# A change to a kernel

A Trainium2 kernel in raw Bass. Each change is traced through the code before it is run; then its result is given, and at the end why.

## The inputs

From the reference program:

~~~python
kernel_name = 'mk_macaron_d1_jaxref_r4_a65c74'
~~~

The reference program's inputs, by name, type and shape:

~~~text
L0_attn_x: float32 [8, 1024, 256]
L0_attn_gamma_h: float32 [256]
L0_attn_wq_h: float32 [256, 512]
L0_attn_wkv_h: float32 [256, 1024]
L0_attn_wo_h: float32 [512, 256]
L0_attn_ln_g: float32 [256]
L0_attn_ln_b: float32 [256]
L0_attn_wqkv_l: float32 [256, 1536]
L0_attn_wo_l: float32 [512, 256]
L0_attn_rt_q: float32 [256]
L0_attn_rt_kv: float32 [256]
L0_ffn_router_w: float32 [256, 8]
L0_ffn_router_b: float32 [8]
L0_ffn_W1: float32 [8, 256, 128]
L0_ffn_b1: float32 [8, 128]
L0_ffn_W2: float32 [8, 128, 256]
L0_ffn_b2: float32 [8, 256]
~~~

## The kernel

This version passes the check below. Parts that the changes do not touch are left out, as marked.

~~~python
from contextlib import ExitStack
import numpy as np
import concourse.bass as bass
from concourse import mybir
F32 = mybir.dt.float32
F32R = mybir.dt.float32r
# ... lines 7 to 12 stand in the diff
P = 128
WIN = 64
KEYS = 4 * WIN
HALO = WIN
NSEL = 256
HEADS, DH = 8, 64
HP = HEADS // 2
LN_EPS = 1e-5
NORM_MIN = 1e-12
# ... lines 22 to 27 stand in the diff
    pe, act, dve, pool, sp = nc.tensor, nc.scalar, nc.vector, nc.gpsimd, nc.sync
    ROWS, N, D = x_in.shape
    E, _, FF = w1.shape
    T = N // P
    C = D // P
    INNER = HEADS * DH
    HC = INNER // P
    TG = T // 2
    NG = TG * P
    ST = NSEL // P
    PADDED = N + 2 * HALO
    GROUPS = 2 * ROWS
# ... lines 40 to 44 left out
    with ctx:
        def sem(name):
            return ctx.enter_context(nc.semaphore(name))
        base = -(-nc.sbuf_base // 64) * 64
        top = [base]
        def room(nbytes):
            at_ = top[0]
            top[0] += -(-nbytes // 32) * 32
            assert top[0] <= nc.sbuf_usable_end, (name_of_last[0], top[0], nc.sbuf_usable_end)
            return at_
        name_of_last = [""]
        def at(name, shape, dt, offset):
            return nc.alloc_sbuf_tensor_at(name, shape, dt, offset=offset)
        def sb(name, shape, dt=F32):
            name_of_last[0] = name
            size = int(np.prod(shape[1:])) * {BF16: 2, U8: 1}.get(dt, 4)
            return at(name, shape, dt, room(size))
# ... lines 62 to 81 left out
            stat.append(dict(st=sb(f"st{i}", [P, TG, 6]), mv=sb(f"mv{i}", [P, TG, 2]), vt=tri[:, 0, :], rs=tri[:, 1, :], nm=tri[:, 2, :]))
        rn = sb("rn", [P, 2, TG])
# ... lines 84 to 90 stand in the diff
        l2nd = sb("l2nd", [P, TG, E])
        wt = sb("wt", [P, 2, TG])
# ... lines 93 to 97 left out
        rden = sb("rden", [P, 4, 2])
        x1_off = room(2 * T * D * 4)
# ... lines 100 to 108 stand in the diff
        srow = at("srow", [P, 2, N], F32, srow_off)
        wst_off = x1_off
        n1, n2, n3, n4 = C * E * FF, E * D, C * 3 * INNER, C * E
        w1_st = at("w1_st", [P, C, E, FF], F32, yr_off)
        w2_st = at("w2_st", [P, E, D], F32, yr_off + n1 * 4)
# ... lines 114 to 122 left out
        oT_s = sb("oT_s", [P, HC, P])
        hin_off = room(2 * C * NSEL * 4)
# ... lines 125 to 133 stand in the diff
        xf_off = room(2 * C * 2 * P * 4)
        xf_t = [at(f"xf_t{i}", [P, C, 2 * P], F32, xf_off + i * C * 2 * P * 4) for i in range(2)]
        scj = at("scj", [P, D], F32, xf_off + C * 2 * P * 4)
# ... lines 137 to 139 left out
        b2_s = sb("b2s", [64 + E, D], F32R)
        xb = [sb(f"xb{i}", [P, TG, D]) for i in range(3)]
        gT = sb("gT", [64 + E, TG, P], F32R)
        y_t = sb("y_t", [P, TG, D])
        hf = [sb(f"hf{i}", [P, NG]) for i in range(NH)]
        hl = [sb(f"hl{i}", [P, NG], F32R) for i in range(NH)]
        hh = [sb(f"hh{i}", [P, NG], F32R) for i in range(NH)]
# ... lines 147 to 158 stand in the diff
        s_const, s_small, s_late, s_wld = sem("const"), sem("small_ld"), sem("late_ld"), [sem(f"w_ld{i}") for i in range(5)]
        s_whi, s_wlo, s_wst, s_wback = sem("w_hi"), sem("w_lo"), sem("w_stored"), sem("w_back")
        s_gz = sem("gT_zero")
        s_ld = [sem(f"x_ld{i}") for i in range(3)]
        s_st = [sem(f"x_st{i}") for i in range(3)]
        s_rt, s_ex, s_gTh, s_gT = sem("route"), sem("exp2"), sem("gT_hi"), sem("gT_all")
        s_h, s_ge, s_hl, s_o, s_acc, s_ba = sem("hidden"), sem("gelu"), sem("h_lo"), sem("expert"), sem("acc"), sem("bias_acc")
        s_xhi, s_xlo = sem("xt_hi"), sem("xt_lo")
        s_bn = [sem(f"bn{i}") for i in range(3)]
        s_mv = [sem(f"mv_ready{i}") for i in range(3)]
        s_var = [sem(f"var{i}") for i in range(3)]
        s_rs = [sem(f"rs_ready{i}") for i in range(3)]
        s_rstd = [sem(f"rstd{i}") for i in range(3)]
        s_norm = [sem(f"normed{i}") for i in range(3)]
        s_full = sem("job_full")
        s_qkv, s_srow, s_hin, s_hp = sem("qkv_left"), sem("srow_left"), sem("hin"), sem("hp_left")
        s_ald = [sem(f"a_ld{i}") for i in range(2)]
        s_ast = [sem(f"a_st{i}") for i in range(2)]
        s_rn, s_xlf, s_xll, s_halo = sem("rn_step"), sem("xl_f"), sem("xl_lo"), sem("halo")
        s_dot, s_yr = sem("dot"), sem("yr")
        s_sim, s_nm, s_soft, s_tp, s_pt, s_pv = sem("sim"), sem("nmax_ready"), sem("soft"), sem("probT_p"), sem("probT_s"), sem("pv")
# ... lines 180 to 186 stand in the diff
            return own + nxt
        def ffn_first(k):
            return [("T", k, 0), ("T", k, 1), ("lg", k, 0)]
        def items_of(b, a):
            if a < LEAD:
                return None
            if a < A_SLOTS:
                i = a - LEAD
                return (40 * (b - 1) + 32 + i, 10 * (b - 1) + 8 + i // HP, i % HP) if b > 0 else None
            i = a - A_SLOTS
# ... lines 197 to 203 stand in the diff
            if u < 0:
                return None
            it = items_of(u // SLOTS, u % SLOTS)
            return None if it is None else it[0]
        def attn_jobs(b, a):
            jobs = []
# ... lines 210 to 214 left out
            if b < ROWS:
                if a < LEAD:
                    jobs += [("qkv", b, i) for i in range(4 * a, 4 * a + 4)]
                elif a < A_SLOTS:
                    i = 16 + a - LEAD
                    jobs += [("qkv", b, i)] + ([("qkv", b, 24)] if a == A_SLOTS - 1 else [])
                    if a < LEAD + 4:
                        jobs += [("srow", b, a - LEAD)]
                if s == 26:
                    jobs += [("ga", b, 0)]
                if s in (28, 29):
# ... lines 226 to 231 stand in the diff
            return jobs
        def tile_at(j):
            if not 0 <= j < 40 * ROWS:
# ... lines 235 to 237 left out
        def heavy_tile(n):
            return n % 10 >= T
        def row_jobs0():
            return [("zt", 0, i) for i in range(4)]
        job_no = {}
        for k in range(GROUPS):
            for job in (ffn_first(0) if k == 0 else []):
                job_no[job] = len(job_no)
            for s in range(10):
                for job in ffn_jobs(k, s, GROUPS - 1):
                    job_no[job] = len(job_no)
        for job in row_jobs0():
            job_no[job] = len(job_no)
        for b_, a_ in slots():
# ... lines 252 to 259 stand in the diff
        def jbank(job):
            return 6 + job_no[job] % 2
        job_in_order = list(job_no)
# ... lines 263 to 290 left out
        def rank_count(b, r, t, half):
            n = 1
            for rr in range(2):
                for tt in range(T):
                    n += (tt > 0) + (tt < T - 1)
                    if (rr, tt, 0) == (r, t, half):
                        return b * NRK + n
                    n += 2
# ... lines 299 to 317 stand in the diff
                sp.wait_ge(s_ba, 2 * (k + 1))
                sp.dma_start(half(x1_v if k < GROUPS else out_v, k), xb[k % 3][:, :, :]).then_inc(s_st[k % 3], 16)
            ffn_load(0)
            sp.dma_start(rw_st[:, :, :], router_w.rearrange("(c p) n -> p c n", p=P)).then_inc(s_wld[0], 16)
            sp.dma_start(w1_st[:, 0, :, :], w1.rearrange("e (c p) f -> p c e f", p=P)[:, 0]).then_inc(s_wld[1], 16)
            sp.dma_start(w1_st[:, 1, :, :], w1.rearrange("e (c p) f -> p c e f", p=P)[:, 1]).then_inc(s_wld[2], 16)
            sp.dma_start(w2_st[:, :, :], w2.rearrange("e p n -> p e n")).then_inc(s_wld[3], 16)
            ffn_load(1)
            sp.dma_start(wqkv_st[:, :, :], wqkv.rearrange("(c p) n -> p c n", p=P)).then_inc(s_wld[4], 16)
            ffn_load(2)
            sp.dma_start(wqh_s[:, :, :], wq_h.rearrange("(c p) n -> p c n", p=P)).then_inc(s_late, 16)
            sp.dma_start(wkvh_s[:, :, :], wkv_h.rearrange("(c p) n -> p c n", p=P)).then_inc(s_late, 16)
            sp.dma_start(wol_s[:, :, :], wo_l.rearrange("(c p) n -> p c n", p=P)).then_inc(s_late, 16)
            sp.dma_start(woh_s[:, :, :], wo_h.rearrange("(c p) n -> p c n", p=P)).then_inc(s_late, 16)
            sp.wait_ge(s_wlo, 6)
            for n in range(2):
                sp.dma_start(w1_d[n], w1_s[n][:, :, :, :].rearrange("p c e f -> p (c e f)").bitcast(F32)).then_inc(s_wst, 16)
                sp.dma_start(w2_d[n], w2_s[n][:, :, :].rearrange("p e n -> p (e n)").bitcast(F32)).then_inc(s_wst, 16)
            sp.dma_start(b2_d, b2_s[:, :].bitcast(F32)).then_inc(s_wst, 16)
            for k in range(GROUPS):
# ... lines 338 to 340 left out
                if k in (1, 3):
                    attn_load(k // 2, x1_v)
            def selected_load(b, r):
                sp.wait_ge(s_sct[r], 16 * T * (b + 1))
                if r == 0 and b > 0:
# ... lines 346 to 357 stand in the diff
                    for n in range(2):
# ... lines 359 to 371 stand in the diff
                sp.wait_ge(s_ast[i], 16 * (ROWS // 2))
            for k in range(GROUPS, 2 * GROUPS):
# ... lines 374 to 376 left out
            for i in range(3):
                sp.wait_ge(s_st[i], 16 * ((2 * GROUPS - 1 - i) // 3 + 1))
        def attn_load(b, x1_v):
            for k in (2 * b, 2 * b + 1):
                sp.wait_ge(s_st[k % 3], 16 * (k // 3 + 1))
            if b >= 2:
                sp.wait_ge(s_ast[b % 2], 16 * (b // 2))
            else:
                sp.wait_ge(s_wlo, 7)
            sp.dma_start(x1[b % 2][:, :, :], x1_v[b]).then_inc(s_ald[b % 2], 16)
        def pe_program():
# ... lines 388 to 391 left out
            def claim(job):
                if job_no[job] >= 2:
                    pe.wait_ge(*left(job_in_order[job_no[job] - 2]))
                return jbank(job)
            def ffn_turn(k, pr):
                pe.wait_ge(s_norm[0], 2 * k + pr + 1)
                tb = claim(("T", k, pr))
                tp = view(tb, "p (c n) -> p c n", c=C)
                for j in range(2):
                    for c in range(C):
                        ins = pe.transpose(tp[:, c, j * P:(j + 1) * P], y_t[:, 2 * pr + j, c * P:(c + 1) * P], ident[:, :])
                ins.then_inc(s_full)
            def ffn_logits(k):
                pe.wait_ge(s_xlo, 2 * k + 2)
                tb = claim(("lg", k, 0))
                lgp = bank[tb][:, 0:TG * 2 * E].rearrange("p (t w e) -> p t w e", w=2, e=E)
                for j in range(TG):
                    col = HALO + (k % 2) * NG + j * P
                    for c in range(C):
                        for n in range(2):
                            ins = pe.matmul(lgp[:, j, :, :], xt[n][:, c, col:col + P], rw_s[:, c, :, :],
                                            start=(c == 0 and n == 0), stop=(c == C - 1 and n == 1))
                ins.then_inc(s_full)
            def ffn_gates(k):
# ... lines 416 to 419 left out
                ins.then_inc(s_full)
            def ffn_bias(k, pr):
# ... lines 422 to 425 left out
                ins.then_inc(s_full)
# ... lines 427 to 500 left out
            def heavy_project(b, i):
# ... lines 502 to 517 left out
                ins.then_inc(s_full)
# ... lines 519 to 551 left out
            def values(j):
# ... lines 553 to 563 left out
                ins.then_inc(s_pv)
            def out_proj(n):
# ... lines 566 to 572 left out
                ins.then_inc(s_full)
            def job(kind, x, i):
# ... lines 575 to 578 left out
                elif kind == "ga":
                    gather(x, i)
                elif kind == "hp":
# ... lines 582 to 587 stand in the diff
            pe.wait_ge(s_wlo, 1)
            for pr in range(2):
                ffn_turn(0, pr)
            ffn_logits(0)
            pe.wait_ge(s_wlo, 6)
# ... lines 593 to 596 left out
            for b, a in slots():
# ... lines 598 to 607 left out
                    job(*what)
                if item_back(b, a, 4) is not None:
# ... lines 610 to 618 stand in the diff
        def act_program():
            def split(dst, src, ld, zero=False):
                act.wait_ge(*ld)
                act.activation(dst, src, ACT.Copy).then_inc(s_whi)
# ... lines 623 to 630 stand in the diff
                    ins = act.activation(y_t[:, q, :], xb[k % 3][:, q, :], ACT.Identity, bias=stat[0]["nm"][:, q:q + 1], scale=stat[0]["rs"][:, q:q + 1])
                ins.then_inc(s_norm[0])
            def ffn_hi(k, pr):
                job = ("T", k, pr)
                act.wait_ge(s_full, job_no[job] + 1)
                if k % GROUPS >= 2:
                    act.wait_ge(s_h, E * (k - 1))
                col = HALO + (k % 2) * NG + pr * 2 * P
                act.activation(xt[0][:, :, col:col + 2 * P], view(jbank(job), "p (c n) -> p c n", c=C), ACT.Copy).then_inc(s_xhi)
            def ffn_gates(k):
                job = ("gt", k, 0)
                act.wait_ge(s_full, job_no[job] + 1)
                if k % GROUPS > 0:
                    act.wait_ge(s_full, job_no["bias", k - 1, 1] + 1)
                gp = view(jbank(job), "p (t n) -> p t n", t=TG)[0:E]
                act.activation(gT[0:E, :, :], gp, ACT.Copy)
                act.activation(gT[64:64 + E, :, :], gp, ACT.Copy).then_inc(s_gTh)
            def ffn_gelu(i):
# ... lines 649 to 654 stand in the diff
                for s in range(10):
# ... lines 656 to 664 left out
            def attn_y(p):
# ... lines 666 to 668 left out
                if b > 0:
                    act.wait_ge(s_yr, T * b)
# ... lines 671 to 675 left out
            def attn_z(p):
# ... lines 677 to 679 left out
                if b > 0:
                    act.wait_ge(s_full, job_no["zt", b - 1, 3] + 1)
# ... lines 682 to 686 left out
            def attn_yr(b, t):
                if t == 0:
                    act.wait_ge(s_dot, 2 * T * (b + 1))
                    act.wait_ge(s_rn, 5 * 2 * (b + 1))
# ... lines 691 to 700 stand in the diff
                if kind == "zt":
# ... lines 702 to 708 left out
                    for c in range(C):
                        act.activation(xt[0][:, c, col:col + 2 * P], tp[:, c, :], ACT.Identity, bias=lnb_s[:, c:c + 1], scale=lng_s[:, c:c + 1])
                        ins = act.activation(xf_t[i % 2][:, c, :], tp[:, c, :], ACT.Identity, bias=lnb_s[:, c:c + 1], scale=lng_s[:, c:c + 1])
                    ins.then_inc(s_xlf)
                elif kind == "qkv":
                    if x == 0 and i == 0:
# ... lines 715 to 721 stand in the diff
                            ins = act.activation(qT[:, ch, g * NG:(g + 1) * NG], pv[:, :], ACT.Copy, scale=DH ** -0.5)
                        else:
                            ins = act.activation(kT[:, ch, HALO + g * NG:HALO + (g + 1) * NG], pv[:, :], ACT.Copy)
                    else:
                        if i == 16 and x > 0:
                            act.wait_ge(s_pv, 40 * x - 8)
                        ins = act.activation(V[:, i - 16, :], pv[:, :], ACT.Copy)
                    ins.then_inc(s_qkv)
                elif kind == "srow":
                    if x > 0 and i == 0:
                        act.wait_ge(s_rk, NRK * x)
                    act.activation(srow[:, i // 2, (i % 2) * 512:(i % 2 + 1) * 512], pv[:, :], ACT.Copy).then_inc(s_srow)
                elif kind == "ga":
                    if x > 0:
                        act.wait_ge(s_full, job_no["hp", x - 1, 5] + 1)
# ... lines 737 to 739 left out
                elif kind == "hp":
                    if i < 4:
                        dst = hq if i < 2 else hk
# ... lines 743 to 753 stand in the diff
                if j >= 4:
# ... lines 755 to 764 left out
            def turned(j):
                act.wait_ge(s_tp, j + 1)
                if j >= 2:
                    act.wait_ge(s_pv, j - 1)
                act.activation(probT[j % 2][:, :, :], view(3 + j % 2, "p (a n) -> p a n", a=4), ACT.Copy).then_inc(s_pt)
            def values_left(n):
                act.wait_ge(s_pv, 40 * (n // 10) + 4 * (n % 10) + HP)
                if n >= 1:
                    act.wait_ge(s_full, job_no["op", n - 1, 0] + 1)
                act.activation(oT_s[:, :, :], view(5, "p (c n) -> p c n", c=HC), ACT.Copy).then_inc(s_oT)
# ... lines 775 to 778 left out
            act.dma_start(lng_s[:, :], ln_g.rearrange("(c p) -> p c", p=P), allow_slow_non_contiguous=True).then_inc(s_small, 16)
# ... lines 780 to 788 stand in the diff
            ffn_hi(0, 0)
            ffn_hi(0, 1)
# ... lines 791 to 793 left out
            act.wait_ge(s_const, CONST)
            for at_ in (0, 32):
                act.activation(b2_s[at_:at_ + E, :], b2_st[:, :], ACT.Copy).then_inc(s_whi)
# ... lines 797 to 807 left out
            for b, a in slots():
# ... lines 809 to 818 left out
                    evac(*what)
# ... lines 820 to 825 stand in the diff
                if b + 1 < ROWS:
                    if s in (8, 10):
# ... lines 828 to 837 stand in the diff
            def stats(i, n, tiles):
# ... lines 839 to 849 left out
                    ins = dve.bn_aggr(stat[i]["mv"][:, j, :], stat[i]["st"][:, j, :])
# ... lines 851 to 858 stand in the diff
                dve.wait_ge(s_xhi, 2 * k + pr + 1)
                col = HALO + (k % 2) * NG + pr * 2 * P
                ins = dve.tensor_tensor(xt[1][:, :, col:col + 2 * P], view(jbank(job), "p (c n) -> p c n", c=C),
                                        xt[0][:, :, col:col + 2 * P].bitcast(F32), ALU.subtract)
                ins.then_inc(s_xlo)
            def ffn_route(k):
                n = NR * k
                job = ("lg", k, 0)
                lgp = bank[jbank(job)][:, 0:TG * 2 * E].rearrange("p (t w e) -> p t w e", w=2, e=E)
                dve.wait_ge(s_full, job_no[job] + 1)
                dve.tensor_tensor(lg[:, :, :], lgp[:, :, 0, :], rb_s[:, :].unsqueeze(1).broadcast_to([P, TG, E]), ALU.add).then_inc(s_rt)
                dve.wait_ge(s_rt, n + 1)
                dve.tensor_tensor(lg[:, :, :], lgp[:, :, 1, :], lg[:, :, :], ALU.add).then_inc(s_rt)
                dve.wait_ge(s_rt, n + 2)
                dve.tensor_reduce(lmax[:, :], lg[:, :, :], AX_X, ALU.max).then_inc(s_rt)
                by_j = lg[:, :, :].unsqueeze(2).broadcast_to([P, TG, E, E])
                by_e = lg[:, :, :].unsqueeze(3).broadcast_to([P, TG, E, E])
                dve.tensor_tensor(cmp_g[:, :, :, :], by_j, by_e, ALU.is_gt).then_inc(s_rt)
                dve.tensor_tensor(cmp_e[:, :, :, :], by_j, by_e, ALU.is_equal).then_inc(s_rt)
                dve.wait_ge(s_rt, n + 5)
                dve.tensor_tensor(cmp_e[:, :, :, :], cmp_e[:, :, :, :], lower_e[:, :, :].unsqueeze(1).broadcast_to([P, TG, E, E]), ALU.mult).then_inc(s_rt)
                dve.wait_ge(s_rt, n + 6)
                dve.tensor_tensor(cmp_g[:, :, :, :], cmp_g[:, :, :, :], cmp_e[:, :, :, :], ALU.add).then_inc(s_rt)
                dve.wait_ge(s_rt, n + 7)
                dve.tensor_reduce(lrank[:, :, :], cmp_g[:, :, :, :], AX_X, ALU.add).then_inc(s_rt)
                dve.wait_ge(s_rt, n + 8)
                dve.scalar_tensor_tensor(out=l2nd[:, :, :], in0=lrank[:, :, :], scalar=1.0, in1=lg[:, :, :], op0=ALU.is_equal, op1=ALU.mult).then_inc(s_rt)
                dve.wait_ge(s_rt, n + 9)
                dve.tensor_reduce(t2nd[:, :], l2nd[:, :, :], AX_X, ALU.add).then_inc(s_rt)
                dve.wait_ge(s_rt, n + 10)
                dve.tensor_tensor(t2nd[:, :], t2nd[:, :], lmax[:, :], ALU.subtract).then_inc(s_rt)
            def ffn_gate(k):
                n = NR * k
                dve.wait_ge(s_ex, k + 1)
                dve.tensor_scalar(wt[:, 0, :], t2nd[:, :], 1.0, 2.0, ALU.add, ALU.mult).then_inc(s_rt)
                dve.wait_ge(s_rt, n + 12)
                dve.reciprocal(wt[:, 0, :], wt[:, 0, :]).then_inc(s_rt)
                dve.wait_ge(s_rt, n + 13)
                dve.tensor_tensor(wt[:, 1, :], t2nd[:, :], wt[:, 0, :], ALU.mult).then_inc(s_rt)
                dve.wait_ge(s_rt, n + 14)
                w_of = [wt[:, i, :].unsqueeze(2).broadcast_to([P, TG, E]) for i in range(2)]
                dve.scalar_tensor_tensor(out=place_1[:, :, :], in0=lrank[:, :, :], scalar=1.0, in1=w_of[1], op0=ALU.is_equal, op1=ALU.mult).then_inc(s_rt)
                g = gate[:, k % 2, :, :]
                dve.scalar_tensor_tensor(out=g, in0=lrank[:, :, :], scalar=0.0, in1=w_of[0], op0=ALU.is_equal, op1=ALU.mult).then_inc(s_rt)
                dve.wait_ge(s_rt, n + 16)
                dve.tensor_tensor(g, g, place_1[:, :, :], ALU.add).then_inc(s_rt)
# ... lines 905 to 909 left out
            def ffn_acc(k, e):
# ... lines 911 to 913 left out
                for t in range(TG):
# ... lines 915 to 922 left out
                    dve.scalar_tensor_tensor(out=x, in0=bank[ob][:, (t % 2) * D:(t % 2 + 1) * D], scalar=gate[:, k % 2, t, e:e + 1], in1=x,
                                             op0=ALU.mult, op1=ALU.add).then_inc(s_acc)
# ... lines 925 to 948 left out
            def split(dst, src, hi, n):
                dve.wait_ge(s_whi, n)
                dve.tensor_tensor(dst, src, hi.bitcast(F32), ALU.subtract).then_inc(s_wlo)
# ... lines 952 to 959 left out
            def dots(b, t):
                dve.wait_ge(s_norm[1], 2 * b + t // TG + 1)
                if t == 0 and b > 0:
                    dve.wait_ge(s_full, job_no["srow", b - 1, 3] + 1)
# ... lines 964 to 966 left out
                for r in range(2):
# ... lines 968 to 970 left out
                    dve.tensor_tensor_reduce(scj[:, :], y_row[:, t, :], rt_s[:, r, :], 1.0, 0.0, ALU.mult, ALU.add, scol[:, r, t:t + 1]).then_inc(s_dot)
            def rank_piece(b, i):
# ... lines 973 to 986 left out
                if half == 0:
# ... lines 988 to 991 left out
                    if t > 0:
                        dve.tensor_scalar(jk[:, 0:t * P], srow[:, r, 0:t * P], s, 0.0, ALU.is_gt, ALU.add, accum_out=k4[:, 0:1]).then_inc(s_rk)
                    if t < T - 1:
                        dve.tensor_scalar(jk[:, t * P:N - P], srow[:, r, (t + 1) * P:N], s, 0.0, ALU.is_ge, ALU.add, accum_out=k4[:, 1:2]).then_inc(s_rk)
                else:
# ... lines 997 to 1000 left out
                    if t == T - 1:
                        dve.wait_ge(s_rk, rank_count(b, r, t, 1))
# ... lines 1003 to 1011 stand in the diff
                if j >= 4:
# ... lines 1013 to 1024 left out
            def reciprocals(j):
                dve.wait_ge(s_soft, 2 * (j + 1))
                if j >= 4:
                    dve.wait_ge(s_pn, j - 3)
# ... lines 1029 to 1034 stand in the diff
                    dve.wait_ge(s_full, job_no[job] + 1)
                    dve.tensor_tensor(x1[b % 2][:, t, :], pv[:, 0:D], x1[b % 2][:, t, :], ALU.add).then_inc(s_x2)
            dve.wait_ge(s_const, CONST)
            ffn_stats(0)
# ... lines 1039 to 1056 left out
            for b, a in slots():
# ... lines 1058 to 1060 left out
                if b < ROWS and a < LEAD:
                    dots(b, 2 * a)
                    dots(b, 2 * a + 1)
                for what in attn_jobs(b, a):
# ... lines 1065 to 1085 stand in the diff
            def rstd(i, n, after):
                t = stat[i]
                pool.wait_ge(s_mv[i], n + 1)
                if n > 0:
                    pool.wait_ge(s_norm[i], after)
                    pool.wait_ge(s_rstd[i], n)
                pool.tensor_scalar(t["vt"][:, :], t["mv"][:, :, 1], LN_EPS, None, ALU.add).then_inc(s_var[i])
                pool.tensor_scalar(t["nm"][:, :], t["mv"][:, :, 0], -1.0, None, ALU.mult).then_inc(s_var[i])
                pool.wait_ge(s_var[i], 2 * n + 1)
                pool.tensor_tensor(t["rs"][:, :], t["vt"][:, :], minus_half[:, :], ALU.pow).then_inc(s_rs[i])
                pool.wait_ge(s_rs[i], n + 1)
                pool.wait_ge(s_var[i], 2 * n + 2)
                pool.tensor_tensor(t["nm"][:, :], t["nm"][:, :], t["rs"][:, :], ALU.mult).then_inc(s_rstd[i])
            def row_norm(p):
# ... lines 1100 to 1102 left out
                if b > 0:
                    pool.wait_ge(s_yr, T * b)
                pool.tensor_tensor(n, mv[:, :, 0], mv[:, :, 0], ALU.mult).then_inc(s_rn)
                pool.wait_ge(s_rn, 5 * p + 1)
                pool.tensor_tensor(n, n, mv[:, :, 1], ALU.add).then_inc(s_rn)
                pool.wait_ge(s_rn, 5 * p + 2)
                pool.tensor_scalar(n, n, float(D), NORM_MIN ** 2, ALU.mult, ALU.max).then_inc(s_rn)
# ... lines 1110 to 1112 left out
                pool.tensor_scalar(n, n, float(D) ** 0.5, None, ALU.mult).then_inc(s_rn)
            def exp2nd(k):
                pool.wait_ge(s_rt, NR * k + 11)
                pool.tensor_tensor(t2nd[:, :], euler[:, :], t2nd[:, :], ALU.pow).then_inc(s_ex)
# ... lines 1117 to 1131 left out
            def scatter(b, r, t):
                pool.wait_ge(s_place, 2 * b + r + 1)
# ... lines 1134 to 1148 stand in the diff
            n = 0
            pool.memset(gT[:].bitcast(F32), 0.0).then_inc(s_const)
            pool.memset(b2_s[:].bitcast(F32), 0.0).then_inc(s_const)
            pool.memset(ident[:], 0.0).then_inc(s_const)
            pool.memset(later[:], 0.0).then_inc(s_const)
            pool.memset(not_later[:], 1.0).then_inc(s_const)
            pool.memset(lower_e[:], 1.0).then_inc(s_const)
            pool.memset(minus_half, -0.5).then_inc(s_const)
            pool.memset(euler, float(np.e)).then_inc(s_const)
            pool.memset(mask[:], 0.0).then_inc(s_const)
# ... lines 1159 to 1176 stand in the diff
            exp2nd(0)
            for k in range(GROUPS):
                ffn_group(k, GROUPS - 1)
                if k in (12, 13):
                    rstd(1, k - 12, k - 12)
                if k in (14, 15):
                    rstd(2, k - 14, 2 * (k - 14))
# ... lines 1184 to 1189 stand in the diff
                pool.wait_ge(s_st[i], 16 * ((GROUPS - 1 - i) // 3 + 1))
            pool.wait_ge(s_wst, 16 * 5)
            pool.memset(kT[:, :, 0:HALO], 0.0).then_inc(s_halo)
            pool.memset(kT[:, :, HALO + N:PADDED], 0.0).then_inc(s_halo)
            for b, a in slots():
# ... lines 1195 to 1200 stand in the diff
                    if 27 <= s < 32:
                        scatter(b, 1, s - 27)
# ... lines 1203 to 1205 left out
                if b + 1 < ROWS:
                    if s in (7, 9):
                        rstd(1, 2 * (b + 1) + (s - 7) // 2, 2 * (b + 1) + (s - 7) // 2)
                    if s in (14, 20):
                        p = 2 * (b + 1) + (s - 14) // 6
                        rstd(2, p, 2 * p)
# ... lines 1212 to 1227 stand in the diff
        pool_program()
        sp_program()
# ... lines 1230 to 1247 left out
~~~

## The check

Each version is built for the chip and then run in the instruction-level simulator with its race detector on. The run must end, and the outputs must be finite and agree with the reference within bounds. A version can fail by a data race, a semaphore race, a deadlock, NaN or inf, wrong values, a read of memory that it has not written, or a refusal by the build. The simulator fills memory that was never written with NaN and refuses most reads of bytes that still belong to an earlier tile. The race detector takes semaphore waits and drains, with what follows from them, as order. Queue order serves between TensorE's matmuls and transposes, except in the row-tile case below; on another engine it does not order a compute instruction's write after an earlier compute instruction's read, whatever the distance. It also counts as data races, when nothing orders them, two engines on one PSUM bank and 32-partition quadrant, reads included; two matmuls from different row tiles of one tiling mode into one bank and quadrant; and two Pool instructions in which different Q7 cores both read or both write the same 16 partitions, the cores being counted from each operand's start partition. A wait on an engine's compute instruction covers its earlier compute instructions. Most reads of SBUF or PSUM bytes last written under another tensor's name are refused, padding included.

## Change 1, to the kernel above

~~~diff
--- before.py
+++ after.py
@@ -7,6 +7,7 @@
 BF16 = mybir.dt.bfloat16
 U8 = mybir.dt.uint8
 U32 = mybir.dt.uint32
+I32 = mybir.dt.int32
 ALU = mybir.AluOpType
 ACT = mybir.ActivationFunctionType
 AX_X = mybir.AxisListType.X
@@ -22,6 +23,7 @@
 MASKED = -1e30
 LEAD, B_SLOTS = 4, 32
 A_SLOTS = LEAD + 8
+HADD = 10
 SLOTS = A_SLOTS + B_SLOTS
 def build(nc, x_in, gamma_h, wq_h, wkv_h, wo_h, ln_g, ln_b, wqkv, wo_l, rt_q, rt_kv,
           router_w, router_b, w1, b1, w2, b2, out):
@@ -84,7 +86,9 @@
         scol = sb("scol", [P, 2, T])
         rank4 = sb("rank4", [P, 2, T, 4])
         rank = sb("rank", [P, 2, T])
-        place = sb("place", [P, ROWS, 3, T], U32)
+        place = sb("place", [P, ROWS, 2, T], U32)
+        token = sb("token", [P, ROWS, ST], U32)
+        token_i = sb("token_i", [P, T], I32)
         lg = sb("lg", [P, TG, E])
         lmax = sb("lmax", [P, TG])
         lrank = sb("lrank", [P, TG, E])
@@ -100,9 +104,9 @@
         x1 = [at(f"x1_{i}", [P, T, D], F32, x1_off + i * T * D * 4) for i in range(2)]
         xt_off = room(2 * C * PADDED * 4)
         xt = (at("xt_hi", [P, C, PADDED], F32R, xt_off), at("xt_lo", [P, C, PADDED], F32R, xt_off + C * PADDED * 4))
-        yr_off = room(2 * T * D * 4)
-        yr = at("yr", [P, T, D], F32, yr_off)
-        z_row = at("z_row", [P, T, D], F32, yr_off + T * D * 4)
+        yr_off = room(T * (2 * D + 1) * 4)
+        yr = at("yr", [P, T, D + 1], F32, yr_off)
+        z_row = at("z_row", [P, T, D], F32, yr_off + T * (D + 1) * 4)
         y_off = room(T * D * 4)
         y_row = at("y_row", [P, T, D], F32, y_off)
         srow_off = room(2 * N * 4)
@@ -125,9 +129,10 @@
         hin = [at(f"hin{r}", [P, C, NSEL], F32, hin_off + r * C * NSEL * 4) for r in range(2)]
         hq = sb("hq", [P, HC, NSEL])
         hk = sb("hk", [P, HC, NSEL])
-        hv_off = room(ST * INNER * 4)
+        hrow_size = -(-ST * (D + 1) * 4 // 32) * 32
+        hv_off = room(max(ST * INNER * 4, 2 * hrow_size))
         hv = at("hv", [P, ST, INNER], F32, hv_off)
-        hrow = [at(f"hrow{r}", [P, ST, D], F32, hv_off + r * ST * D * 4) for r in range(2)]
+        hrow = [at(f"hrow{r}", [P, ST, D + 1], F32, hv_off + r * hrow_size) for r in range(2)]
         junk = sb("junk", [P, 2, N - P], U8)
         sjunk = sb("sjunk", [P, 2, D], U8)
         ho = sb("ho", [P, ST, D])
@@ -147,12 +152,11 @@
         cmp_g = sb("cmp_g", [P, TG, E, E], BF16)
         cmp_e = sb("cmp_e", [P, TG, E, E], BF16)
         x1_d = nc.dram_tensor("x1_d", [ROWS, N, D], F32, kind="Internal").ap()
-        x2_d = nc.dram_tensor("x2_d", [ROWS, N, D], F32, kind="Internal").ap()
+        x2_d = [nc.dram_tensor(f"x2_d{b}", [N, D], F32, kind="Internal").ap() for b in range(ROWS)]
         w1_d = nc.dram_tensor("w1_d", [2, P, n1], F32, kind="Internal").ap()
         w2_d = nc.dram_tensor("w2_d", [2, P, n2], F32, kind="Internal").ap()
         b2_d = nc.dram_tensor("b2_d", [64 + E, D], F32, kind="Internal").ap()
-        hs_d = [nc.dram_tensor(f"hs_d{r}", [N, D], F32, kind="Internal").ap() for r in range(2)]
-        ho_d = [nc.dram_tensor(f"ho_d{b}", [NSEL + 1, D], F32, kind="Internal").ap() for b in range(ROWS)]
+        hs_d = [nc.dram_tensor(f"hs_d{r}", [N, D + 1], F32, kind="Internal").ap() for r in range(2)]
         bank = [ctx.enter_context(nc.psum_tensor(f"bank{i}", [P, 512], F32)) for i in range(8)]
         def view(i, pattern, **kw):
             return bank[i][:, :].rearrange(pattern, **kw)
@@ -180,7 +184,7 @@
         s_rden, s_pn, s_oT, s_x2, s_ho = sem("rden_ready"), sem("prob_normed"), sem("oT_ready"), sem("x2"), sem("ho_ready")
         s_rk, s_place = sem("rank_step"), sem("place")
         s_sct, s_hld = [sem(f"scattered{r}") for r in range(2)], [sem(f"hrow_ld{r}") for r in range(2)]
-        s_hst, s_zero, s_hadd = sem("ho_stored"), sem("zero_rows"), [sem(f"heavy_added{i}") for i in range(3)]
+        s_tok, s_num, s_hadd = sem("token"), sem("token_numbers"), sem("heavy_added")
         def ffn_jobs(k, s, last):
             nxt = [] if k == last else [("T", k + 1, 0)] if s == 4 else [("T", k + 1, 1)] if s == 5 else [("lg", k + 1, 0)] if s == 8 else []
             own = [("gt", k, 0)] if s == 2 else [("bias", k, s - 6)] if s in (6, 7) else []
@@ -197,7 +201,7 @@
             return (40 * b + i, 10 * b + i // HP, i % HP) if b < ROWS else None
         def slots():
             for b in range(ROWS + 1):
-                for a in range(SLOTS if b < ROWS else A_SLOTS + 8):
+                for a in range(SLOTS if b < ROWS else A_SLOTS + 16):
                     yield b, a
         def item_back(b, a, back):
             u = SLOTS * b + a - back
@@ -226,6 +230,10 @@
                     jobs += [("hp", b, s - 28)]
                 if b + 1 < ROWS and 24 <= s < 28:
                     jobs += [("zt", b + 1, s - 24)]
+            if b == ROWS and a in (LEAD + 4, LEAD + 5):
+                jobs += [("T", GROUPS, a - LEAD - 4)]
+            if b == ROWS and a == LEAD + 7:
+                jobs += [("lg", GROUPS, 0)]
             j = item_back(b, a, 6)
             if j is not None and j % HP == HP - 1:
                 jobs += [("op", tile_at(j)[0], 0)]
@@ -252,8 +260,6 @@
             for job in attn_jobs(b_, a_):
                 job_no[job] = len(job_no)
         for k in range(GROUPS, 2 * GROUPS):
-            for job in (ffn_first(GROUPS) if k == GROUPS else []):
-                job_no[job] = len(job_no)
             for s in range(10):
                 for job in ffn_jobs(k, s, 2 * GROUPS - 1):
                     job_no[job] = len(job_no)
@@ -299,19 +305,19 @@
                     if (rr, tt, 1) == (r, t, half):
                         return b * NRK + n
                 n += 1
-        def heavy_adds(k):
-            return len(range(k, GROUPS - 1, -3))
-        CONST = 17
+        CONST = 18
         def sp_program():
             x_v = x_in.rearrange("b (t p) d -> b p t d", p=P)
             out_v = out.rearrange("b (t p) d -> b p t d", p=P)
             x1_v = x1_d.rearrange("b (t p) d -> b p t d", p=P)
-            x2_v = x2_d.rearrange("b (t p) d -> b p t d", p=P)
+            x2_v = [x.rearrange("(t p) d -> p t d", p=P) for x in x2_d]
             def half(v, k):
-                return v[k % GROUPS // 2, :, (k % 2) * TG:(k % 2 + 1) * TG, :]
+                return v[k % GROUPS // 2][:, (k % 2) * TG:(k % 2 + 1) * TG, :]
             def ffn_load(k):
                 if k >= 3:
                     sp.wait_ge(s_st[k % 3], 16 * (k // 3))
+                if k >= GROUPS:
+                    sp.wait_ge(s_hadd, 16 * ST * (k % GROUPS // 2 + 1))
                 sp.dma_start(xb[k % 3][:, :, :], half(x_v if k < GROUPS else x2_v, k)).then_inc(s_ld[k % 3], 16)
             def ffn_store(k):
                 sp.wait_ge(s_acc, 4 * E * (k + 1))
@@ -346,12 +352,6 @@
                     sp.wait_ge(s_pv, 40 * b)
                 sp.dma_start(hrow[r][:, :, :], hs_d[r][0:NSEL, :].rearrange("(s p) d -> p s d", p=P)).then_inc(s_hld[r], 16)
             for b in range(ROWS + 1):
-                if b > 0:
-                    selected_load(b - 1, 1)
-                    sp.wait_ge(s_x2, T * b)
-                    sp.dma_start(x2_v[b - 1], x1[(b - 1) % 2][:, :, :]).then_inc(s_ast[(b - 1) % 2], 16)
-                    if b + 1 < ROWS:
-                        attn_load(b + 1, x1_v)
                 if b == ROWS:
                     sp.wait_ge(s_pv, 40 * (ROWS - 1) + 32)
                     sp.wait_ge(s_wst, 16 * 5)
@@ -359,13 +359,14 @@
                         sp.dma_start(w1_s[n][:, :, :, :].rearrange("p c e f -> p (c e f)").bitcast(F32), w1_d[n]).then_inc(s_wback, 16)
                         sp.dma_start(w2_s[n][:, :, :].rearrange("p e n -> p (e n)").bitcast(F32), w2_d[n]).then_inc(s_wback, 16)
                     sp.dma_start(b2_s[:, :].bitcast(F32), b2_d).then_inc(s_wback, 16)
-                    sp.wait_ge(s_ast[0], 16)
-                    sp.wait_ge(s_ast[1], 16)
                     for k in range(GROUPS, GROUPS + 3):
                         ffn_load(k)
                 if b > 0:
-                    sp.wait_ge(s_ho, ST * b)
-                    sp.dma_start(ho_d[b - 1][0:NSEL, :].rearrange("(s p) d -> p s d", p=P), ho[:, :, :]).then_inc(s_hst, 16)
+                    selected_load(b - 1, 1)
+                    sp.wait_ge(s_x2, T * b)
+                    sp.dma_start(x2_v[b - 1], x1[(b - 1) % 2][:, :, :]).then_inc(s_ast[(b - 1) % 2], 16)
+                    if b + 1 < ROWS:
+                        attn_load(b + 1, x1_v)
                 if b < ROWS:
                     selected_load(b, 0)
             for i in range(2):
@@ -582,6 +583,10 @@
                     heavy_project(x, i)
                 elif kind == "zt":
                     z_turn(x, i)
+                elif kind == "T":
+                    ffn_turn(x, i)
+                elif kind == "lg":
+                    ffn_logits(x)
                 else:
                     out_proj(x)
             pe.wait_ge(s_const, CONST)
@@ -610,9 +615,6 @@
                     values(item_back(b, a, 4))
                 for what in todo[3:]:
                     job(*what)
-            for pr in range(2):
-                ffn_turn(GROUPS, pr)
-            ffn_logits(GROUPS)
             pe.wait_ge(s_wback, 16 * 5)
             for k in range(GROUPS, 2 * GROUPS):
                 ffn_group(k, 2 * GROUPS - 1)
@@ -623,8 +625,6 @@
             def ffn_norm(k, pr):
                 act.wait_ge(s_rstd[0], k + 1)
                 act.wait_ge(s_ld[k % 3], 16 * (k // 3 + 1))
-                if k >= GROUPS:
-                    act.wait_ge(s_hadd[k % 3], 16 * TG * heavy_adds(k))
                 if k != 0 and k != GROUPS:
                     act.wait_ge(s_full, job_no["T", k - 1, pr] + 1)
                 for q in (2 * pr, 2 * pr + 1):
@@ -649,6 +649,8 @@
                 act.wait_ge(s_h, i + 1)
                 if i >= NH:
                     act.wait_ge(s_o, 2 * (i - NH) + 2)
+                if i == E * GROUPS:
+                    act.wait_ge(s_full, job_no["op", 10 * ROWS - 1, 0] + 1)
                 act.activation(hf[i % NH][:, :], bank[i % 2][:, :], ACT.Gelu, bias=b1_s[:, i % E:i % E + 1])
                 act.activation(hh[i % NH][:, :], bank[i % 2][:, :], ACT.Gelu, bias=b1_s[:, i % E:i % E + 1]).then_inc(s_ge)
             def ffn_group(k, last):
@@ -691,10 +693,13 @@
                     if b > 0:
                         for r in range(2):
                             act.wait_ge(s_sct[r], 16 * T * b)
-                act.activation(yr[:, t, :], y_row[:, t, :], ACT.Copy, scale=rn[:, t // TG, t % TG:t % TG + 1]).then_inc(s_yr)
+                act.activation(yr[:, t, 0:D], y_row[:, t, :], ACT.Copy, scale=rn[:, t // TG, t % TG:t % TG + 1]).then_inc(s_yr)
             def evac(kind, x, i):
                 job = (kind, x, i)
-                if kind == "op" and not heavy_tile(x):
+                if kind == "op" and not heavy_tile(x) or kind == "lg":
+                    return
+                if kind == "T":
+                    ffn_hi(x, i)
                     return
                 act.wait_ge(s_full, job_no[job] + 1)
                 pv = bank[jbank(job)]
@@ -715,7 +720,6 @@
                         for n in range(3):
                             act.wait_ge(s_st[n], 16 * ((GROUPS - 1 - n) // 3 + 1))
                         act.wait_ge(s_wst, 16 * 5)
-                        act.wait_ge(s_zero, 16 * ROWS)
                     if i < 16:
                         g, kk, ch = i // 8, i // 4 % 2, i % 4
                         if kk == 0:
@@ -743,11 +747,13 @@
                         act.activation(dst[:, 2 * (i % 2):2 * (i % 2) + 2, :], view(jbank(job), "p (j n) -> p j n", j=2), ACT.Copy,
                                        scale=DH ** -0.5 if i < 2 else 1.0).then_inc(s_hp)
                     else:
+                        if i == 4:
+                            act.wait_ge(s_tok, x + 1)
                         act.activation(hv[:, i - 4, :], pv[:, :], ACT.Copy).then_inc(s_hp)
                 else:
                     n = x % 10 - T
                     if n == 0 and x >= 10:
-                        act.wait_ge(s_hst, 16 * (x // 10))
+                        act.wait_ge(s_hadd, 16 * ST * (x // 10))
                     act.activation(ho[:, n, :], pv[:, 0:D], ACT.Copy).then_inc(s_ho)
             def exps(b, a):
                 j, n, hp = items_of(b, a)
@@ -780,9 +786,6 @@
             act.dma_start(lnb_s[:, :], ln_b.rearrange("(c p) -> p c", p=P), allow_slow_non_contiguous=True).then_inc(s_small, 16)
             act.dma_start(rt_s[:, 0, :], rt_q.rearrange("(a n) -> a n", a=1).broadcast_to([P, D]), allow_slow_non_contiguous=True).then_inc(s_small, 16)
             act.dma_start(rt_s[:, 1, :], rt_kv.rearrange("(a n) -> a n", a=1).broadcast_to([P, D]), allow_slow_non_contiguous=True).then_inc(s_small, 16)
-            act.wait_ge(s_const, CONST)
-            for b in range(ROWS):
-                act.dma_start(ho_d[b][NSEL:NSEL + 1, :], b2_s[E:E + 1, :].bitcast(F32)).then_inc(s_zero, 16)
             ffn_norm(0, 0)
             ffn_norm(0, 1)
             split(rw_s[:, :, 0, :], rw_st[:, :, :], (s_wld[0], 16))
@@ -820,6 +823,8 @@
                 j = item_back(b, a, 4)
                 if j is not None and j % HP == HP - 1:
                     values_left(tile_at(j)[0])
+                if b == ROWS and a in (LEAD + 3, LEAD + 4):
+                    ffn_norm(GROUPS, a - LEAD - 3)
                 s = a - A_SLOTS
                 if b < ROWS and LEAD <= a < A_SLOTS:
                     attn_yr(b, a - LEAD)
@@ -828,10 +833,6 @@
                         attn_y(2 * (b + 1) + (s - 8) // 2)
                     if s in (16, 22):
                         attn_z(2 * (b + 1) + (s - 16) // 6)
-            ffn_norm(GROUPS, 0)
-            ffn_norm(GROUPS, 1)
-            ffn_hi(GROUPS, 0)
-            ffn_hi(GROUPS, 1)
             for k in range(GROUPS, 2 * GROUPS):
                 ffn_group(k, 2 * GROUPS - 1)
         def dve_program():
@@ -851,8 +852,6 @@
                 ins.then_inc(s_mv[i])
             def ffn_stats(k):
                 dve.wait_ge(s_ld[k % 3], 16 * (k // 3 + 1))
-                if k >= GROUPS:
-                    dve.wait_ge(s_hadd[k % 3], 16 * TG * heavy_adds(k))
                 stats(0, k, [xb[k % 3][:, j, :] for j in range(TG)])
             def ffn_lo(k, pr):
                 job = ("T", k, pr)
@@ -1003,9 +1002,10 @@
                         dve.tensor_reduce(rank[:, r, :], rank4[:, r, :, :], AX_X, ALU.add).then_inc(s_rk)
             def places(b, r):
                 dve.wait_ge(s_rk, rank_count(b, r, T - 1, 1) + 1)
-                if r == 0:
-                    dve.tensor_scalar(place[:, b, 2, :], rank[:, r, :], float(NSEL), None, ALU.min)
                 dve.tensor_copy(place[:, b, r, :], rank[:, r, :]).then_inc(s_place)
+            def tokens(b):
+                dve.wait_ge(s_hld[0], 16 * (b + 1))
+                dve.tensor_copy(token[:, b, :], hrow[0][:, :, D]).then_inc(s_tok)
             def maxima(b, a):
                 j, n, hp = items_of(b, a)
                 t = n % 10
@@ -1029,6 +1029,12 @@
                 dve.reciprocal(rden[:, j % 4, :], den[:, j % 4, :]).then_inc(s_rden)
             def evac(kind, x, i):
                 job = (kind, x, i)
+                if kind == "T":
+                    ffn_lo(x, i)
+                    return
+                if kind == "lg":
+                    ffn_route(x)
+                    return
                 pv = bank[jbank(job)]
                 if kind == "op" and not heavy_tile(x):
                     b, t = divmod(x, 10)
@@ -1065,21 +1071,22 @@
                     evac(*what)
                 if item_back(b, a, 1) is not None:
                     reciprocals(item_back(b, a, 1))
+                if b == ROWS and a == LEAD + 1:
+                    ffn_stats(GROUPS)
+                if b == ROWS and a == LEAD + 9:
+                    ffn_gate(GROUPS)
                 if b < ROWS:
                     for i in rank_pieces(s):
                         rank_piece(b, i)
                     if s in (10, 26):
                         places(b, (s - 10) // 16)
+                    if s == 27:
+                        tokens(b)
                 if b + 1 < ROWS:
                     if s in (6, 8):
                         attn_stats1(2 * (b + 1) + (s - 6) // 2)
                     if s in (12, 17):
                         attn_stats2(2 * (b + 1) + (s - 12) // 5)
-            ffn_stats(GROUPS)
-            ffn_lo(GROUPS, 0)
-            ffn_lo(GROUPS, 1)
-            ffn_route(GROUPS)
-            ffn_gate(GROUPS)
             for k in range(GROUPS, 2 * GROUPS):
                 ffn_group(k, 2 * GROUPS - 1)
         def pool_program():
@@ -1134,15 +1141,16 @@
                 pool.wait_ge(s_yr, T * b + t + 1)
                 if b > 0:
                     pool.wait_ge(s_hld[r], 16 * b)
+                if b + t + r == 0:
+                    pool.wait_ge(s_num, 1)
                 pool.indirect_dma_start(hs_d[r], bass.IndirectOffsetOnAxis(place[:, b, r, t:t + 1], 0), yr[:, t, :], None).then_inc(s_sct[r], 16)
-            def heavy_add(k):
-                b = k % GROUPS // 2
-                pool.wait_ge(s_ld[k % 3], 16 * (k // 3 + 1))
-                pool.wait_ge(s_hst, 16 * (b + 1))
-                pool.wait_ge(s_zero, 16 * ROWS)
-                for t in range(TG):
-                    pool.indirect_dma_start(xb[k % 3][:, t, :], None, ho_d[b], bass.IndirectOffsetOnAxis(place[:, b, 2, k % 2 * TG + t:k % 2 * TG + t + 1], 0),
-                                            compute_op=ALU.add).then_inc(s_hadd[k % 3], 16)
+            def heavy_add(b, kk):
+                pool.wait_ge(s_ho, ST * (b + 1))
+                pool.wait_ge(s_tok, b + 1)
+                pool.wait_ge(s_ast[b % 2], 16 * (b // 2 + 1))
+                if b + kk > 0:
+                    pool.wait_ge(s_hadd, 16 * (ST * b + kk))
+                pool.indirect_dma_start(x2_d[b], bass.IndirectOffsetOnAxis(token[:, b, kk:kk + 1], 0), ho[:, kk, :], None, compute_op=ALU.add).then_inc(s_hadd, 16)
             def prob_norm(j):
                 pool.wait_ge(s_rden, j + 1)
                 pool.tensor_tensor(prob[j % NP][:, :, :], prob[j % NP][:, :, :], rden[:, j % 4, :].unsqueeze(2).broadcast_to([P, 2, KEYS]), ALU.mult).then_inc(s_pn)
@@ -1159,18 +1167,19 @@
             for part in xt:
                 pool.memset(part[:, :, 0:HALO].bitcast(F32), 0.0)
                 pool.memset(part[:, :, HALO + N:PADDED].bitcast(F32), 0.0)
-            pool.wait_ge(s_const, 9)
+            pool.iota(token_i[:, :], pattern=[[P, T]], base=0, channel_multiplier=1).then_inc(s_const)
+            pool.wait_ge(s_const, 10)
             pool.affine_select(out=ident[:, :], in_=ident[:, :], compare_op=ALU.not_equal, fill=1.0, base=0, pattern=[[-1, P]], channel_multiplier=1).then_inc(s_const)
             pool.affine_select(out=later[:, :], in_=later[:, :], compare_op=ALU.is_ge, fill=1.0, base=0, pattern=[[-1, P]], channel_multiplier=1).then_inc(s_const)
             pool.affine_select(out=not_later[:, :], in_=not_later[:, :], compare_op=ALU.is_ge, fill=0.0, base=0, pattern=[[-1, P]], channel_multiplier=1).then_inc(s_const)
             pool.affine_select(out=lower_e[:, :, :], in_=lower_e[:, :, :], compare_op=ALU.is_ge, fill=0.0, base=-1, pattern=[[1, E], [-1, E]], channel_multiplier=0).then_inc(s_const)
-            pool.wait_ge(s_const, 13)
+            pool.wait_ge(s_const, 14)
             pool.memset(mask[0:WIN, :, 3 * WIN:KEYS], MASKED).then_inc(s_const)
-            pool.wait_ge(s_const, 14)
+            pool.wait_ge(s_const, 15)
             pool.memset(mask[0:WIN, 0, 0:WIN], MASKED).then_inc(s_const)
-            pool.wait_ge(s_const, 15)
+            pool.wait_ge(s_const, 16)
             pool.memset(mask[WIN:P, :, 0:WIN], MASKED).then_inc(s_const)
-            pool.wait_ge(s_const, 16)
+            pool.wait_ge(s_const, 17)
             pool.memset(mask[WIN:P, 2, 3 * WIN:KEYS], MASKED).then_inc(s_const)
             pool.wait_ge(s_const, CONST)
             rstd(0, 0, 0)
@@ -1184,6 +1193,8 @@
                     row_norm(k - 14)
             for i in range(4):
                 xl_lo(0, i)
+            pool.wait_ge(s_wlo, 6)
+            pool.tensor_copy(yr[:, :, D], token_i[:, :]).then_inc(s_num)
             pool.wait_ge(s_o, 2 * E * GROUPS)
             pool.wait_ge(s_full, job_no["bias", GROUPS - 1, 1] + 1)
             for i in range(3):
@@ -1195,6 +1206,15 @@
                 s = a - A_SLOTS
                 if item_back(b, a, 1) is not None:
                     prob_norm(item_back(b, a, 1))
+                if b > 0 and s in (HADD, HADD + 3):
+                    heavy_add(b - 1, (s - HADD) // 3)
+                if b == ROWS and a == LEAD:
+                    pool.wait_ge(s_pv, 40 * (ROWS - 1) + 32)
+                    pool.memset(gT[:].bitcast(F32), 0.0).then_inc(s_gz)
+                if b == ROWS and a == LEAD + 2:
+                    rstd(0, GROUPS, 2 * GROUPS)
+                if b == ROWS and a == LEAD + 8:
+                    exp2nd(GROUPS)
                 if b < ROWS:
                     if 15 <= s < 23:
                         scatter(b, 0, s - 15)
@@ -1212,16 +1232,8 @@
                         row_norm(p)
                     if 24 <= s < 28:
                         xl_lo(b + 1, s - 24)
-            pool.wait_ge(s_pv, 40 * (ROWS - 1) + 32)
-            pool.memset(gT[:].bitcast(F32), 0.0).then_inc(s_gz)
-            for k in range(GROUPS, GROUPS + 3):
-                heavy_add(k)
-            rstd(0, GROUPS, 2 * GROUPS)
-            exp2nd(GROUPS)
             for k in range(GROUPS, 2 * GROUPS):
                 ffn_group(k, 2 * GROUPS - 1)
-                if k + 3 < 2 * GROUPS:
-                    heavy_add(k + 3)
         pe_program()
         act_program()
         dve_program()
~~~

### Trace

1. Hunks in order.
- I32 and HADD = 10 added. `place` loses its third plane. `token` (U32) and `token_i` (I32) are new.
- `yr` becomes [P, T, D+1] and `z_row` shifts. `hrow` becomes [P, ST, D+1] inside an enlarged `hv_off` room.
- `x2_d` is one tensor per row, `hs_d` has D+1 columns, and `ho_d` is gone.
- `s_tok`, `s_num` and a single `s_hadd` replace `s_hst`, `s_zero` and the list.
- Slots of the last pass run to A_SLOTS + 16. The first T and lg jobs of group GROUPS move into `attn_jobs`. CONST = 18.
- SP: `ffn_load` waits on `s_hadd`. The `b == ROWS` block (weights back, three loads) moves in front of `selected_load(b - 1, 1)` and the x2 store.
- PE, ACT, DVE and Pool: first second-FFN steps move into the slots. The gelu gets a wait on the last "op". `tokens` is new, and `heavy_add` scatters with accumulate into `x2_d`.

2. Constants. Nine memsets plus the iota give 10, four affine_selects give 14, and four mask memsets give 18 = CONST. The intermediate waits 14, 15, 16, 17 match.

3. Sizes. The 512-column srow pieces give N = 1024, T = 8. Two D blocks per bank give D = 256, C = 2, ST = 2. The `yr` part is 8·257·4 = 8224 bytes, a multiple of 32. The room is 8·513·4 = 16416, which is what `yr` and `z_row` need. `hrow_size` is 2056 rounded to 2080, and two make 4160 against 4096 for `hv`, so the max holds both.

4. Who writes column D of `yr` before the scatter reads it? `pool.tensor_copy(yr[:, :, D], token_i[:, :]).then_inc(s_num)`, after `s_wlo` 6, since `w1_st` and `w2_st` lie there. Scatter(0,0,0) waits `s_num` 1. Later copies write only `yr[:, t, 0:D]`, so the column survives under its own name. Int32 to F32 of at most 1023 is exact.

5. `tokens(b)` reads `hrow[0]` after `s_hld[0]`. Can `hv` overwrite it first? `hv[:, 1]` starts at byte 2048, under the last 8 bytes of `hrow[0]`. ACT waits `s_tok` x+1 at i == 4, ahead of both hv writes. The next load of `hrow[0]` waits `s_pv` 40·b, which follows the hv reads.

6. `heavy_add`: it waits `s_ho`, `s_tok`, `s_ast` and its own previous increment, so adds are serial and follow the x2 store. The Trainium skill's DMA page asks for unique indices within one scatter and a semaphore wait between an accumulate and another access. Selected tokens are distinct, and `ffn_load` waits 16·ST·(row+1). For k = GROUPS..GROUPS+2 that is 32, 32, 64, met after the adds of rows 0 and 1, long before the end (the code names k = 15, so ROWS is at least 8).

7. PE no longer passes `s_norm[0]` after the whole loop. Are banks 0 to 5 free for the experts? The last `values` waits for transposed probabilities, which follow maxima and exps of that item. The last "op" follows `oT_s`, the ACT read of bank 5. The printed chain holds. Whether `y_t` or `cmp_g` share bytes with attention buffers stands in left-out lines and is not decided here.

8. Order on SP at the last pass, b = ROWS = R. After the edit: `sp.wait_ge(s_pv, 40 * (ROWS - 1) + 32)`, then write-backs and loads, and only then `selected_load(b - 1, 1)`, which loads `hrow[1]` of row R−1. Before the edit this load came first and waited only on the scatters. So `s_hld[1]` cannot reach 16·R until `s_pv` reaches 40(R−1)+32. Who brings `s_pv` there, and does that engine need `hrow[1]` first?

9. `s_pv` is incremented by PE in `values(j)`, once per item. The wait needs item 40(R−1)+31, the last light item, at slot b = R−1, s = 31. PE does `values(item_back(b, a, 4))`, so it comes at u = 44·R − 1 + 4, that is b = R, a = 3. After slot (R, 2) the count is 40(R−1)+31, one short.

10. What must PE have done by then for the heavy items? `items_of(R, 4)` gives item 40(R−1)+32, the first heavy one, at a = LEAD. Its scores need `hq` and `hk`. `hk` is evacuated from hp 2 and 3, which project `hin[1]`, gathered from `hrow[1]` by job ("ga", R−1, 1). The printed part of `attn_jobs` has only ga 0 at s = 26 and hp 0, 1 at s = 28, 29. The rest falls in the left-out lines at its head, for b−1 in the lead slots a = 0..3. Scatters of r = 1 start at s = 27 with five pieces, so three remain, and the gather must come between the last of them and slot 4.

11. Could the gather sit after `values` in slot 3? PE runs the first jobs, then `if item_back(b, a, 4) is not None: values(...)`, then `todo[3:]`. The gather would need index 3 or more in slot 3, with the hk projections behind it. At b = R there are no qkv jobs, the jobs for b−1 seem to be appended first, and at a = 3 no "op" is due (item back 6 is s = 29, j % 4 = 1). The gather therefore appears to stand in slot 3's first three jobs or in an earlier slot, ahead of that `values`. The exact slot is not printed.

12. Follow it: PE at ("ga", R−1, 1) waits for `s_hld[1]` 16·R. SP has not issued that load, because it waits for `s_pv` 40(R−1)+32. `s_pv` stops at 40(R−1)+31 or lower, because the remaining `values` stand behind the gather in PE's stream. Each waits for the other. No DMA or other engine increments `s_pv`. For rows b < R the block is skipped and the order is the old one, so the run reaches the last pass before it stops.

13. Other waits on that pass, briefly. Pool at a = LEAD also waits `s_pv` +32, and alone this is harmless, since its norm of the last light item came at a = 0. DVE `ffn_stats(GROUPS)` at LEAD+1 waits loads from the same stuck SP.

14. Weighing. Columns, token numbers, constants and the accumulate scatter close on printed lines. Unproved aliasing of early second-FFN buffers would be met only after SP's loads. The moved SP block makes the load of `hrow[1]` wait for a `values` that PE issues behind the gather of `hrow[1]`, a cycle on every schedule if the gather stands in the lead slots as the heavy items' start demands. The forecast is a hang.

Verdict before the run: it deadlocks (chance of passing: 19 in 100).

### Result

The version deadlocked.

~~~text
DeadlockException: Deadlock detected!
simulate(): machine quiescent with 10 timeline(s) still parked — deadlock:
  Core 0: PE waits for SP, SP waits for PE.
  Core 0: PE is stuck at I-11031 (EventSemaphore, just before kernel.py:500): hrow_ld1 (Sem180) is 112 and must be >= 128. SP I-32427 (DMACopy, kernel.py:353) would add 16, but comes 12 instructions after I-32411, where SP is stuck.
  Core 0: SP is stuck at I-32411 (EventSemaphore, just before kernel.py:359): pv (Sem169) is 310 and must be >= 312. PE I-11046 (Matmult, kernel.py:563) would add 1, but comes 13 instructions after I-11031, where PE is stuck; 9 more instructions would add to it.
  Core 0: DVE is stuck at I-26999 (TensorReduce, kernel.py:1023): sim (Sem164) is 624 and must be >= 625. PE I-11075 (Matmult, kernel.py:543) would add 1, but comes 35 instructions after I-11031, where PE is stuck; 15 more instructions would add to it.
  Core 0: ACT is stuck at I-19560 (EventSemaphore, just before kernel.py:742): job_full (Sem149) is 496 and must be >= 497. PE I-11035 (Matmult, kernel.py:500) would add 1, but comes 4 instructions after I-11031, where PE is stuck; 103 more instructions would add to it.
  Core 0: PL is stuck at I-317
~~~

## Trying a fix

Steps 8 and 12 found it. `hrow_ld1` 112 against 128 is seven loads of eight, so ROWS is 8; `pv` 310 against 312 = 40·7+32 places PE in slot (8, 2), before its `values`. Only the load of `hrow[1]` must precede SP's `s_pv` wait.

~~~diff
--- before.py
+++ after.py
@@ -353,4 +353,6 @@
                 sp.dma_start(hrow[r][:, :, :], hs_d[r][0:NSEL, :].rearrange("(s p) d -> p s d", p=P)).then_inc(s_hld[r], 16)
             for b in range(ROWS + 1):
+                if b > 0:
+                    selected_load(b - 1, 1)
                 if b == ROWS:
                     sp.wait_ge(s_pv, 40 * (ROWS - 1) + 32)
@@ -363,5 +365,4 @@
                         ffn_load(k)
                 if b > 0:
-                    selected_load(b - 1, 1)
                     sp.wait_ge(s_x2, T * b)
                     sp.dma_start(x2_v[b - 1], x1[(b - 1) % 2][:, :, :]).then_inc(s_ast[(b - 1) % 2], 16)
~~~

The load now waits only for the scatters, which Pool issues without `s_pv` 312, so PE can reach the last light `values` and release SP. Loads for GROUPS to GROUPS+2 need adds of rows 0 and 1 only, and the x2 store still follows. Counts and space do not change. The risk is what the hang hid: `y_t`, `cmp_g` or a bank used early beside heavy items, whose placement is not printed. A pass is more likely than not. Chance of passing: 76 in 100.

The patched version passed the check.

The run confirms that the cycle between SP and PE is gone and that no second fault stops this version; it was not run on a chip. The patch cures the fault. It gives up no part of the change: the weights and first loads still come before the x2 store. By the printed waits, moving that block back behind the store should also serve (not run), but it gives that up. That Pool issues its last r = 1 scatters in time rests partly on left-out lines.

## Why change 1 failed

Each stream passes its waits in order, and only PE increments `s_pv`, in `values`; this comes from code and message. Before the change SP issued `selected_load(b - 1, 1)` ahead of the same wait, so the load needed only its scatters. A chip would hang too (not run). The Trainium skill's page on debugging hangs names unsatisfiable semaphore waits as a cause.

The trace in hindsight. The forecast was right, by the real cause; steps 8, 9 and 12 decide it and hold.

Steps 10 and 11 rested on left-out job lines and inferred where PE needs `hrow[1]`. The message settles it: PE stops after slot (8, 1)'s `values` and before slot (8, 2)'s, inside the trace's "or lower". Step 7's doubt about bytes shared by the early second-FFN steps is settled for the checker by the patched version, which keeps those steps. The trace named no second fault, and none showed.

To carry over. When a block with a semaphore wait is moved ahead of a DMA on one issuing engine, find the instruction that meets the wait and check that its engine does not first need that DMA, directly or through another engine. Here that took counting slots in the last pass.
